# A change to a kernel

A Trainium2 kernel in raw Bass. Each change is traced through the code before it is run; then its result is given, and at the end why.

## The inputs

From the reference program:

~~~python
kernel_name = 'mk_cond_seq_d4_seqx_r2_b2d2cf'
~~~

The reference program's inputs, by name, type and shape:

~~~text
x: float32 [16, 512, 512]
condB_dt: float32 [16]
itok_B_34_63: int32 [16]
fside_Bx16xSxS_0: float32 [16, 16, 512, 512]
itok_B_0_15: int32 [16]
condB_theta: float32 [16]
condB_phi: float32 [16]
mask_Bx1xSxS_bk0: bool [16, 1, 512, 512]
L0_cond_A_grid: float32 [2, 512, 512]
L0_cond_B_grid: float32 [3, 512, 512]
L1_cond_W_ada: float32 [512, 1024]
L1_cond_b_ada: float32 [1024]
L1_cond_Wq: float32 [512, 512]
L1_cond_bq: float32 [512]
L1_cond_Wk: float32 [512, 512]
L1_cond_bk: float32 [512]
L1_cond_Wv: float32 [512, 512]
L1_cond_bv: float32 [512]
L1_cond_Wo: float32 [512, 512]
L1_cond_bo: float32 [512]
L1_cond_W1: float32 [512, 2048]
L1_cond_b1: float32 [2048]
L1_cond_W2: float32 [2048, 512]
L1_cond_b2: float32 [512]
L1_cond_g2: float32 [512]
L1_cond_beta2: float32 [512]
L2_cond_down_W: float32 [128, 512]
L2_cond_down_b: float32 [128]
L2_cond_up_W: float32 [512, 128]
L2_cond_up_b: float32 [512]
L2_cond_expert_W: float32 [16, 128, 128]
L2_cond_expert_b: float32 [16, 128]
L2_cond_domain_emb: float32 [16, 128]
L2_cond_ln_gamma: float32 [512]
L2_cond_ln_beta: float32 [512]
~~~

## The kernel

This version passes the check below. Parts that the changes do not touch are left out, as marked.

~~~python
from contextlib import ExitStack
import numpy as np
import concourse.bass as bass
from concourse import mybir
F32 = mybir.dt.float32
F32R = mybir.dt.float32r
BF16 = mybir.dt.bfloat16
U8 = mybir.dt.uint8
I32 = mybir.dt.int32
ALU = mybir.AluOpType
ACT = mybir.ActivationFunctionType
P = 128
B, S, D = 16, 512, 512
NH, DH = 16, 32
FF = 2048
A, E = 128, 16
TB = S // P
KB = D // P
G = NH * DH // P
HG = P // DH
NF = FF // P
EPS = 1e-5
QSCALE = float(DH) ** -0.5
MASKED = -3.0e38
MIN_START = 1.0e30
MAGIC = 12582912.0
# ... lines 27 to 38 stand in the diff
        self.eng, self.sem, self.base, self.n = eng, sem, base, 0
    def mark(self, ins):
        ins.then_inc(self.sem, 1)
        self.n += 1
    def sync(self):
        self.eng.wait_ge(self.sem, self.base + self.n)
    def __call__(self, ins):
        self.mark(ins)
        self.sync()
# ... lines 48 to 72 left out
def field_step(nc, x, A_grid, B_grid, dt, x1):
    R = S // P
    with ExitStack() as ctx:
        sb = lambda name, shape, t=F32: ctx.enter_context(nc.sbuf_tensor(name, shape, t))
        sem = lambda name: ctx.enter_context(nc.semaphore(name))
# ... lines 78 to 92 left out
        dve_step = sem("dve_step")
# ... lines 94 to 96 left out
        STEPS = 24
# ... lines 98 to 172 left out
def field_edges(nc, x, A_grid, B_grid, dt, x1):
    NE = 4
    with ExitStack() as ctx:
        sb = lambda name, shape, t=F32: ctx.enter_context(nc.sbuf_tensor(name, shape, t))
        sem = lambda name: ctx.enter_context(nc.semaphore(name))
# ... lines 178 to 183 left out
        with nc.Block() as block:
            @block.sync
            def _(sp):
                count = 0
# ... lines 188 to 239 left out
def prepare(nc, keep, step_id, domain, theta, phi, W_ada, b_ada, down_W, up_W, expert_W, expert_b, emb,
            freqs, lane, ada_rows, sel_rows, sel_turned):
    ident = keep["ident"]
    with ExitStack() as ctx:
        sb = lambda name, shape, t=F32: ctx.enter_context(nc.sbuf_tensor(name, shape, t))
        sem = lambda name: ctx.enter_context(nc.semaphore(name))
        bank = [ctx.enter_context(nc.psum_tensor(f"prep_bank{i}", [P, 512], F32)) for i in range(4)]
# ... lines 247 to 261 left out
        turn = sb("turn", [P, 2, B])
# ... lines 263 to 400 left out
def layers(nc, keep, x1, mask, bias, ada_rows, sel_turned, Wq, bq, Wk, bk, Wv, bv, Wo, bo, W1, b1, W2, b2, g2, beta2,
           down_b, up_b, gamma, beta, out):
    ident, scal, down, up_T = keep["ident"], keep["scal"], (keep["down_hi"], keep["down_lo"]), keep["up_T"]
    with ExitStack() as ctx:
        sb = lambda name, shape, t=F32: ctx.enter_context(nc.sbuf_tensor(name, shape, t))
        sem = lambda name: ctx.enter_context(nc.semaphore(name))
        bank = [ctx.enter_context(nc.psum_tensor(f"bank{i}", [P, 512], F32)) for i in range(8)]
        proj, score, turned, context, turns = bank[0:2], bank[2:4], bank[4:6], bank[6], bank[6:8]
        ff_sum = bank[2:6]
        col = {n: sb(f"{n}_col", [P, w]) for n, w in (("bq", G), ("bk", G), ("bv", G), ("b1", NF), ("g2", KB), ("beta2", KB), ("down_b", 1))}
        row = {n: sb(f"{n}_row", [P, D]) for n in ("bo", "b2", "up_b", "gamma", "beta")}
        minus_half = sb("minus_half", [P, TB])
        scale_row, shift_row = sb("scale_row", [P, D]), sb("shift_row", [P, D])
# ... lines 414 to 420 stand in the diff
        stats, agg, fence = sb("stats", [P, TB, 6]), sb("agg", [P, TB, 2]), sb("fence", [P, 8])
        var, rstd = sb("var", [P, TB]), sb("rstd", [P, TB])
        V = sb("V", [P, TB, D])
        Vg = sb("Vg", [P, HG, TB, DH])
        wide = sb("wide", [P, 2, 512])
        parts = sb("parts", [P, 4, 512], F32R)
        stack = sb("stack", [P, HG, 2, 512], F32R)
        prob = [sb(f"prob{j}", [P, TB, S]) for j in range(HG)]
        low, total, inv = (sb(n, [P, 16]) for n in ("low", "total", "inv"))
        probT = sb("probT", [P, TB, S])
        ctxT = sb("ctxT", [P, G, S])
        gel = sb("gel", [P, 2, 512])
# ... lines 433 to 436 left out
        consts_in, half_set = sem("consts_in"), sem("half_set")
        x_in, ada_in, mask_in, sel_in = sem("x_in"), sem("ada_in"), sem("mask_in"), sem("sel_in")
        raw_in = [sem(f"raw_in{s}") for s in range(4)]
        bias_in = [[sem(f"bias_in{j}_{h}") for h in range(2)] for j in range(HG)]
        stack_in = [sem(f"stack_in{j}") for j in range(HG)]
# ... lines 442 to 449 stand in the diff
        v_copied, vg_copied = sem("v_copied"), sem("vg_copied")
        qk_hi, qk_lo = sem("qk_hi"), sem("qk_lo")
        bias_masked, score_full, scored, exped, inverted, normed = (sem(n) for n in ("bias_masked", "score_full", "scored", "exped", "inverted", "normed"))
        probT_full, probT_copied, pv_done, ctx_copied = (sem(n) for n in ("probT_full", "probT_copied", "pv_done", "ctx_copied"))
        ctx_hi, ctx_lo = sem("ctx_hi"), sem("ctx_lo")
        z2_ready, res_biased, geled, g_hi, g_lo, ff2_done = (sem(n) for n in ("z2_ready", "res_biased", "geled", "g_hi", "g_lo", "ff2_done"))
        y_ready, y_biased, hid_wide, hid_ready, mixed, out_ready = (sem(n) for n in ("y_ready", "y_biased", "hid_wide", "hid_ready", "mixed", "out_ready"))
        rows_of = lambda t, b: t[bass.ds(b, 1)].rearrange("o (t p) c -> p (o t) c", p=P)
        bcast = lambda t: t[:].unsqueeze(1).to_broadcast([P, TB, D])
        weight = lambda s, h: w[s][:, h, :].rearrange("p (k n) -> p k n", k=8)
        def chunk_item(b, i, c):
            i, c = (i + 1, c - 4) if c >= 4 else (i, c)
            s = (c + 2) % 4
            return s, ITEMS[s] * b + F_ITEM[s] + i
# ... lines 464 to 470 stand in the diff
                for signal in stack_in:
                    sp.sem_inc(signal, 64)
                for n, src, wd in (("bq", bq, G), ("bk", bk, G), ("bv", bv, G), ("b1", b1, NF), ("g2", g2, KB), ("beta2", beta2, KB), ("down_b", down_b, 1)):
                    sp.dma_start(col[n][:], src.rearrange("(k p) -> p k", p=P), allow_slow_non_contiguous=True).then_inc(consts_in, 16)
                for n, src in (("bo", bo), ("b2", b2), ("up_b", up_b), ("gamma", gamma), ("beta", beta)):
                    sp.dma_start(row[n][:], src.partition_broadcast(P)).then_inc(consts_in, 16)
                def load_weight(s, count, first, second):
                    sp.wait_ge(w_hi[s], count + START)
                    sp.wait_ge(w_lo[s], count + START)
                    for dst, src in (first, second):
# ... lines 481 to 489 stand in the diff
                    src = bias[bass.ds(b, 1), bass.ds(HG * g + j, 1)].rearrange("o h (t p) k -> p (o h t) k", p=P)
                    for h in range(2):
                        sp.dma_start(prob[j][:, 2 * h:2 * h + 2, :], src[:, 2 * h:2 * h + 2, :]).then_inc(bias_in[j][h], 16)
                def load_stack(b, g, j):
                    for quad, (q, step) in enumerate(((0, 2), (1, 1), (0, 3), (1, 2))):
                        sp.dma_start(stack[DH * quad:DH * (quad + 1), j, :, :].bitcast(F32),
                                     parts[DH * j:DH * (j + 1), q:q + step + 1:step, :].bitcast(F32)).then_inc(stack_in[j], 16)
                def group(b, g):
                    n = 4 * b + g
                    sp.wait_ge(probT_full, 16 * n + 4 + START)
                    load_bias(b, g + 1, 0)
                    sp.wait_ge(qk_hi, 2 * n + 4)
                    sp.wait_ge(qk_lo, 2 * n + 4)
                    for j in range(HG):
                        if j == 3:
                            sp.wait_ge(probT_full, 16 * n + 8 + START)
                            load_bias(b, g + 1, 1)
                        if j:
                            sp.wait_ge(score_full, 16 * n + 4 * j + 4)
                        load_stack(b, g + 1, j)
                    for j in (2, 3):
                        sp.wait_ge(probT_full, 16 * n + 4 * j + 4 + START)
                        load_bias(b, g + 1, j)
# ... lines 513 to 555 stand in the diff
                pool.wait_ge(half_set, 1)
                pool.wait_ge(consts_in, 16 * 12)
                def split_lo(s, count):
                    pool.wait_ge(w_hi[s], count + 1 + START)
                    pool.tensor_tensor(w[s][:, 1, :], w_raw[s], w[s][:, 0, :].bitcast(F32), ALU.subtract).then_inc(w_lo[s], 1)
# ... lines 561 to 594 stand in the diff
                    split_lo(*chunk_item(b, 0, 2))
# ... lines 596 to 607 stand in the diff
                    act.wait_ge(raw_in[s], 32 * (count + 1))
                    act.activation(w[s][:, 0, :], w_raw[s], ACT.Copy).then_inc(w_hi[s], 1)
                def turn_hi_from(b, n, src, k):
                    act.activation(xT[0][:, k, :], src, ACT.Copy).then_inc(turn_hi, 1)
# ... lines 612 to 616 left out
                def group(b, g, first, last):
                    n = 4 * b + g
                    for i in range(16):
                        m = 16 * n + i
                        act.wait_ge(probT_full, m + 1 + START)
                        act.wait_ge(pv_done, (64 * b if first and i < 4 else m - 3) + START)
                        act.activation(probT[:, i % 4, :], turned[i % 2][:], ACT.Copy).then_inc(probT_copied, 1)
# ... lines 624 to 657 stand in the diff
                        exp(b, 64 * b + m, m)
                    group(b, 0, True, False)
                    with act.Fori(1, G - 1) as g:
                        group(b, g, False, False)
                    group(b, G - 1, False, True)
                    for g in range(G):
                        if g == 0:
                            act.wait_ge(ctx_copied, NH * b + NH + START)
                        act.activation(xT[0][:, g, :], ctxT[:, g, :], ACT.Copy).then_inc(ctx_hi, 1)
                    act.wait_ge(score_full, 64 * (b + 1))
                    for c in range(2):
                        split_hi(*chunk_item(b, 0, c))
                    act.wait_ge(proj_full[1], FILLS * b + FILL_O + 2 + START)
# ... lines 671 to 674 left out
                    def chunk(i, c, last):
                        f, s = 4 * i + c, c % 2
                        act.wait_ge(proj_read[s], FILLS * b + FILL_F + 2 * i + c // 2 + 1 + START)
                        act.wait_ge(g_lo, NF * b + f - 1 + START)
                        act.activation(gel[:, s, :], wide[:, s, :], ACT.Gelu_apprx_sigmoid).then_inc(geled, 1)
                        act.wait_ge(geled, NF * b + f + 1)
                        act.wait_ge(ff2_done, NF * b + f - 1 + START)
                        act.activation(parts[:, 2 * s, :], gel[:, s, :], ACT.Copy).then_inc(g_hi, 1)
                        if not (last and c):
                            act.wait_ge(ff2_done, NF * b + f + START)
                            split_hi(*chunk_item(b, i, c + 3))
                    with act.Fori(0, NF // 4 - 1) as i:
                        for c in range(4):
# ... lines 688 to 698 stand in the diff
            @block.tensor
            def _(t):
                def split_product(dst, stat, mov, ks, start, stop):
                    n, count = 0, 3 * len(ks)
                    for k in ks:
                        for hs, hm in ((0, 0), (0, 1), (1, 0)):
                            mm = t.matmul(dst, stat(hs, k), mov(hm, k), start=start and n == 0, stop=stop and n == count - 1)
# ... lines 706 to 729 stand in the diff
                    if qb == 0:
                        t.wait_ge(stack_in[j], 64 * (4 * b + g + 1) + 64)
                    t.matmul(score[mm % 2][:], stack[:, j, 0, qb * P:(qb + 1) * P], stack[:, j, 1, :], start=True, stop=True) \
                        .then_inc(score_full, 1)
                def pv(b, m, mm, vals):
# ... lines 735 to 739 left out
                    t.matmul(context[DH * j:DH * (j + 1), :], Vg[:, j, kb, :], probT[:, kb, :], start=kb == 0, stop=kb == TB - 1,
                             tile_position=(0, DH * j)).then_inc(pv_done, 1)
                def group(b, g, first, last):
                    n = 4 * b + g
                    for i in range(16):
# ... lines 745 to 749 left out
                        for q in range(TB):
                            mm = t.transpose(turned[i % 2][:, q * P:(q + 1) * P], prob[j][:, q, kb * P:(kb + 1) * P], ident[:])
                        mm.then_inc(probT_full, 1)
# ... lines 753 to 772 stand in the diff
                    with t.Fori(1, G - 1) as g:
                        group(b, g, False, False)
                    group(b, G - 1, False, True)
                    for mm in (14, 15):
                        pv(b, 64 * b + 48 + mm, mm, None)
                    t.wait_ge(ctx_hi, G * b + G)
# ... lines 779 to 785 stand in the diff
                    t.wait_ge(turn_lo, TURNS * b + 2 * KB + START)
                    def ff1(i, c):
                        s, count = chunk_item(b, i, c)
                        t.wait_ge(w_lo[s], count + 1 + START)
                        t.wait_ge(proj_read[c % 2], FILLS * b + FILL_F + 2 * i + c // 2 + START)
                        split_product(proj[c % 2][:], lambda h, k: weight(s, h)[:, k, :], lambda h, k: xT[h][:, k, :], range(KB), True, True) \
                            .then_inc(proj_full[c % 2], 1)
                    def ff2(i, c, start, stop):
                        s, _ = chunk_item(b, i, c)
                        t.wait_ge(g_lo, NF * b + 4 * i + c + 1 + START)
                        for q in range(TB):
                            mm = split_product(ff_sum[q][:], lambda h, _: parts[:, 2 * (c % 2) + h, q * P:(q + 1) * P],
                                               lambda h, _: w[s][:, h, 512:1024], range(1), start, stop)
                        mm.then_inc(ff2_done, 1)
# ... lines 800 to 803 left out
                    with t.Fori(1, NF // 4) as i:
# ... lines 805 to 809 left out
                    ff2(NF // 4 - 1, 3, False, True)
                    t.wait_ge(y_ready, b + 1)
                    for k in range(KB):
                        turn(b, 2 * KB + k, tok, k)
# ... lines 814 to 852 stand in the diff
                    else:
                        ins = v.tensor_scalar(wide[:, 0, :], proj[0][:], bias_col, QSCALE, ALU.add, ALU.mult)
                    ins.then_inc(proj_read[c], 1)
                def qk_lo_part(b, g, c):
                    v.wait_ge(qk_hi, 8 * b + 2 * g + c + 1)
                    v.tensor_tensor(parts[:, 2 * c + 1, :], wide[:, c, :], parts[:, 2 * c, :].bitcast(F32), ALU.subtract).then_inc(qk_lo, 1)
# ... lines 859 to 865 left out
                def await_scores(n, i):
                    v.wait_ge(score_full, 16 * n + i + 1)
                    if i % 2 == 0:
                        v.wait_ge(bias_masked, 8 * n + i // 2 + 1 + START)
# ... lines 870 to 881 left out
                def group(b, g, first, last):
                    n = 4 * b + g
                    for i in range(16):
# ... lines 885 to 894 left out
                            take_context(b, g if i > 2 else g - 1, (i - 6) // 4 % 4)
                        if i == 3:
                            copy_v(b, g, 3, 16 * n)
# ... lines 898 to 925 stand in the diff
                        copy_v(b, 0, j, 64 * b)
                    for i in range(6):
                        await_scores(4 * b, i)
# ... lines 929 to 935 left out
                    with v.Fori(1, G - 1) as g:
                        group(b, g, False, False)
                    group(b, G - 1, False, True)
                    take_context(b, G - 1, 3)
                    for g in range(G):
# ... lines 941 to 969 stand in the diff
                        ins = v.tensor_tensor(tok[:, q, :], ff_sum[q][:], res[:, q, :], ALU.add)
                    ins.then_inc(y_ready, 1)
                    for k in range(KB):
                        turn_lo_part(b, 2 * KB + k, k, turns[k % 2][:])
                    v.wait_ge(proj_full[0], FILLS * b + FILL_L2 + 1 + START)
# ... lines 975 to 992 stand in the diff
                    sines = tok[:].rearrange("p t (q c) -> p (t q) c", c=4)
                    for h in range(2):
                        link.mark(v.tensor_scalar(sines[:, :, 2 * h:2 * h + 2], quads[:, :, 2 * h:2 * h + 2], cur[:, 4 + 2 * h:5 + 2 * h], None, ALU.mult))
                    link.sync()
                    for h in range(2):
                        for c in range(2):
                            a, o = 2 * h + c, 2 * h + 1 - c
                            ins = v.scalar_tensor_tensor(quads[:, :, a], quads[:, :, a], cur[:, 3 + 2 * h:4 + 2 * h], sines[:, :, o],
                                                         ALU.mult, ALU.add if c == 0 else ALU.subtract)
                            if a < 3:
                                link.mark(ins)
                    ins.then_inc(out_ready, 1)
                    link.sync()
                    assert link.n == STEPS, link.n
def program(nc, x, dt, step_id, bias, domain, theta, phi, mask, A_grid, B_grid, W_ada, b_ada, Wq, bq, Wk, bk, Wv, bv,
            Wo, bo, W1, b1, W2, b2, g2, beta2, down_W, down_b, up_W, up_b, expert_W, expert_b, emb, gamma, beta,
            freqs, lane, identity, out):
    x1 = nc.dram_tensor("x1", [B, S, D], F32).ap()
    ada_rows = nc.dram_tensor("ada_rows", [B, 2 * D], F32).ap()
# ... lines 1012 to 1016 left out
        sb = lambda name, shape, t=F32: ctx.enter_context(nc.sbuf_tensor(name, shape, t))
# ... lines 1018 to 1059 left out
~~~

## The check

Each version is built for the chip and then run in the instruction-level simulator with its race detector on. The run must end, and the outputs must be finite and agree with the reference within bounds. A version can fail by a data race, a semaphore race, a deadlock, NaN or inf, wrong values, a read of memory that it has not written, or a refusal by the build. The simulator fills memory that was never written with NaN and refuses most reads of bytes that still belong to an earlier tile. The race detector takes semaphore waits and drains, with what follows from them, as order. Queue order serves between TensorE's matmuls and transposes, except in the row-tile case below; on another engine it does not order a compute instruction's write after an earlier compute instruction's read, whatever the distance. It also counts as data races, when nothing orders them, two engines on one PSUM bank and 32-partition quadrant, reads included; two matmuls from different row tiles of one tiling mode into one bank and quadrant; and two Pool instructions in which different Q7 cores both read or both write the same 16 partitions, the cores being counted from each operand's start partition. A wait on an engine's compute instruction covers its earlier compute instructions. Most reads of SBUF or PSUM bytes last written under another tensor's name are refused, padding included.

## Change 1, to the kernel above

~~~diff
--- before.py
+++ after.py
@@ -27,12 +27,13 @@
 PI = float(np.pi)
 TWO_PI = (6.28125, 0.0019340515136718750, 1.2556659146713e-06)
 FILLS = 19
-FILL_V, FILL_QK, FILL_O, FILL_F, FILL_L2, FILL_UP = 0, 2, 6, 8, 16, 17
-ITEMS = (10, 6, 4, 4)
-W0_V, W0_QK, W0_O = 0, 1, 5
+FILL_QK0, FILL_V, FILL_QK, FILL_O, FILL_F, FILL_L2, FILL_UP = 0, 1, 2, 6, 8, 16, 17
+ITEMS = (9, 6, 5, 4)
+W0_V, W0_QK, W0_O = 0, 0, 4
 W1_V, W1_O = 0, 1
-F_ITEM = (6, 2, 0, 0)
-START = 2
+W2_QK0 = 0
+F_ITEM = (5, 2, 1, 0)
+START = 4
 TURNS = 12
 class Link:
     def __init__(self, eng, sem, base=0):
@@ -414,7 +415,7 @@
         mask8, mask_add = sb("mask8", [P, TB, S], U8), sb("mask_add", [P, TB, S], BF16)
         sel_T = sb("sel_T", [A, A])
         cur = sb("cur", [P, 8])
-        tok_in = sb("tok_in", [P, TB, D])
+        xin = sb("xin", [P, TB, D])
         tok = sb("tok", [P, TB, D])
         res = sb("res", [P, TB, D])
         xT = [sb(f"xT{h}", [P, KB, S], F32R) for h in range(2)]
@@ -442,8 +443,8 @@
         out_done = sem("out_done")
         dve_step = sem("dve_step")
         var_ready, rstd_ready = sem("var_ready"), sem("rstd_ready")
-        x_used, tok_ready, mask_ready = sem("x_used"), sem("tok_ready"), sem("mask_ready")
-        tok_biased = sem("tok_biased")
+        tok_ready, mask_ready = sem("tok_ready"), sem("mask_ready")
+        xin_biased = sem("xin_biased")
         w_hi, w_lo = [sem(f"w_hi{s}") for s in range(4)], [sem(f"w_lo{s}") for s in range(4)]
         turn_full, turn_hi, turn_lo, turn_wide = sem("turn_full"), sem("turn_hi"), sem("turn_lo"), sem("turn_wide")
         proj_full, proj_read = [sem(f"proj_full{s}") for s in range(2)], [sem(f"proj_read{s}") for s in range(2)]
@@ -464,7 +465,7 @@
         with nc.Block() as block:
             @block.sync
             def _(sp):
-                for signal in (*w_hi, *w_lo, *proj_full, *proj_read, probT_full, x_used, tok_ready, mask_ready, mixed, ff2_done,
+                for signal in (*w_hi, *w_lo, *proj_full, *proj_read, probT_full, tok_ready, mask_ready, mixed, ff2_done,
                                vg_copied, pv_done, g_lo, turn_lo, scored, probT_copied, ctx_copied, bias_masked, out_ready):
                     sp.sem_inc(signal, START)
                 sp.sem_inc(out_done, 16)
@@ -481,9 +482,9 @@
                         sp.dma_start(dst, src).then_inc(raw_in[s], 16)
                 raw = lambda s, h: w_raw[s][:, 512 * h:512 * h + 512]
                 blocks = lambda s, h: raw(s, h).rearrange("p (k n) -> p k n", k=4)
-                def load_qk(b, g):
-                    load_weight(0, ITEMS[0] * b + W0_QK + g, *(
-                        (blocks(0, h), t[:, bass.ds(P * g, P)].rearrange("(k p) n -> p k n", p=P)) for h, t in ((0, Wq), (1, Wk))))
+                def load_qk(s, count, g):
+                    load_weight(s, count, *(
+                        (blocks(s, h), t[:, bass.ds(P * g, P)].rearrange("(k p) n -> p k n", p=P)) for h, t in ((0, Wq), (1, Wk))))
                 def load_rows(s, count, t, k):
                     load_weight(s, count, *((raw(s, h), t[P * (k + h):P * (k + h + 1), :]) for h in range(2)))
                 def load_bias(b, g, j):
@@ -513,43 +514,50 @@
                 def load_chunk(s, count, f):
                     load_weight(s, count, (blocks(s, 0), W1[:, bass.ds(P * f, P)].rearrange("(k p) n -> p k n", p=P)),
                                 (raw(s, 1), W2[bass.ds(P * f, P), :]))
-                with sp.Fori(0, B) as b:
-                    sp.wait_ge(probT_full, 64 * b + START)
-                    for j in range(2):
-                        load_bias(b, 0, j)
-                    sp.wait_ge(x_used, b + START)
-                    sp.dma_start(tok_in[:], rows_of(x1, b)).then_inc(x_in, 16)
-                    sp.wait_ge(tok_ready, b + START)
-                    sp.dma_start(scale_row[:], ada_rows[bass.ds(b, 1), 0:D].rearrange("o c -> (o c)").partition_broadcast(P)).then_inc(ada_in, 16)
-                    sp.dma_start(shift_row[:], ada_rows[bass.ds(b, 1), D:2 * D].rearrange("o c -> (o c)").partition_broadcast(P)).then_inc(ada_in, 16)
+                def load_input(b, batch):
+                    sp.dma_start(xin[:], rows_of(x1, batch)).then_inc(x_in, 16)
+                    for part, dst in enumerate((scale_row, shift_row)):
+                        sp.dma_start(dst[:], ada_rows[bass.ds(batch, 1), part * D:(part + 1) * D].rearrange("o c -> (o c)").partition_broadcast(P)) \
+                            .then_inc(ada_in, 16)
                     sp.wait_ge(mask_ready, b + START)
-                    sp.dma_start(mask8[:], mask[bass.ds(b, 1), 0].rearrange("o (t p) k -> p (o t) k", p=P)).then_inc(mask_in, 16)
+                    sp.dma_start(mask8[:], mask[bass.ds(batch, 1), 0].rearrange("o (t p) k -> p (o t) k", p=P)).then_inc(mask_in, 16)
+                def load_first_weights(b):
+                    load_qk(2, ITEMS[2] * b + W2_QK0, 0)
                     load_rows(0, ITEMS[0] * b + W0_V, Wv, 0)
                     load_rows(1, ITEMS[1] * b + W1_V, Wv, 2)
-                    for j in range(2, HG):
-                        load_bias(b, 0, j)
-                    load_qk(b, 0)
+                load_input(0, 0)
+                load_first_weights(0)
+                for j in range(HG):
+                    load_bias(0, 0, j)
+                with sp.Fori(0, B) as b:
+                    following = (b + 1) % B
                     sp.wait_ge(mixed, b + START)
                     sp.dma_start(sel_T[:], sel_turned[bass.ds(b, 1)].rearrange("o a c -> a (o c)")).then_inc(sel_in, 16)
-                    load_qk(b, 1)
+                    load_qk(0, ITEMS[0] * b + W0_QK + 1, 1)
                     load_rows(1, ITEMS[1] * b + W1_O, Wo, 2)
-                    sp.wait_ge(ff2_done, NF * b + START)
                     sp.wait_ge(qk_hi, 8 * b + 2)
                     sp.wait_ge(qk_lo, 8 * b + 2)
                     for j in range(HG):
                         load_stack(b, 0, j)
-                    load_qk(b, 2)
+                    load_qk(0, ITEMS[0] * b + W0_QK + 2, 2)
                     group(b, 0)
-                    load_qk(b, 3)
+                    load_qk(0, ITEMS[0] * b + W0_QK + 3, 3)
                     group(b, 1)
                     load_rows(0, ITEMS[0] * b + W0_O, Wo, 0)
                     group(b, 2)
                     sp.wait_ge(vg_copied, NH * (b + 1) + START)
                     for c in range(4):
                         load_chunk(*chunk_item(b, 0, c), c)
-                    with sp.Fori(1, NF // 4) as i:
+                    for s in range(2):
+                        sp.wait_ge(proj_read[s], FILLS * b + FILL_O + 2 + START)
+                    load_input(b + 1, following)
+                    for i in range(1, NF // 4):
                         for c in range(4):
                             load_chunk(*chunk_item(b, i, c), 4 * i + c)
+                        sp.wait_ge(probT_full, 64 * (b + 1) + START)
+                        for j in ((0,), (1, 2), (3,))[i - 1]:
+                            load_bias(following, 0, j)
+                    load_first_weights(b + 1)
             @block.gpsimd
             def _(pool):
                 pool.memset(minus_half[:], -0.5).then_inc(half_set, 1)
@@ -561,34 +569,30 @@
                 def root(count):
                     pool.wait_ge(var_ready, count)
                     pool.tensor_tensor(rstd[:], var[:], minus_half[:], ALU.pow).then_inc(rstd_ready, 1)
-                def add_mask(b, g, j):
-                    for h in range(2):
+                def add_mask(b, g, j, halves=(0, 1)):
+                    for h in halves:
                         pool.wait_ge(bias_in[j][h], 16 * (4 * b + g + 1))
                         half = prob[j][:, 2 * h:2 * h + 2, :]
                         pool.tensor_tensor(half, half, mask_add[:, 2 * h:2 * h + 2, :], ALU.add).then_inc(bias_masked, 1)
                 def group(b, g):
-                    for j in (2, 3):
-                        add_mask(b, g, j)
                     add_mask(b, g + 1, 0)
                     split_lo(0, ITEMS[0] * b + W0_QK + g + 2)
-                    add_mask(b, g + 1, 1)
+                    for j in (1, 2, 3):
+                        add_mask(b, g + 1, j)
+                root(1)
+                split_lo(2, W2_QK0)
+                split_lo(0, W0_V)
+                split_lo(1, W1_V)
+                pool.wait_ge(mask_ready, 1 + START)
+                for j in range(HG):
+                    add_mask(0, 0, j)
                 with pool.Fori(0, B) as b:
-                    split_lo(0, ITEMS[0] * b + W0_V)
-                    root(3 * b + 1)
-                    split_lo(1, ITEMS[1] * b + W1_V)
-                    pool.wait_ge(mask_ready, b + 1 + START)
-                    add_mask(b, 0, 0)
-                    split_lo(0, ITEMS[0] * b + W0_QK)
-                    add_mask(b, 0, 1)
                     pool.wait_ge(turn_full, TURNS * b + KB)
-                    pool.tensor_tensor(tok[:], tok[:], bcast(row["bo"]), ALU.add).then_inc(tok_biased, 1)
+                    pool.tensor_tensor(xin[:], xin[:], bcast(row["bo"]), ALU.add).then_inc(xin_biased, 1)
                     split_lo(0, ITEMS[0] * b + W0_QK + 1)
+                    split_lo(1, ITEMS[1] * b + W1_O)
                     for g in range(G - 1):
                         group(b, g)
-                        if g == 0:
-                            split_lo(1, ITEMS[1] * b + W1_O)
-                    for j in (2, 3):
-                        add_mask(b, G - 1, j)
                     for c in range(2):
                         split_lo(*chunk_item(b, 0, c))
                     root(3 * b + 2)
@@ -596,12 +600,20 @@
                     pool.wait_ge(z2_ready, b + 1)
                     pool.tensor_tensor(res[:], res[:], bcast(row["b2"]), ALU.add).then_inc(res_biased, 1)
                     split_lo(*chunk_item(b, 0, 3))
-                    with pool.Fori(1, NF // 4) as i:
-                        for c in range(4):
-                            split_lo(*chunk_item(b, i, c))
+                    for c in range(4):
+                        split_lo(*chunk_item(b, 1, c))
+                    pool.wait_ge(mask_ready, b + 2 + START)
+                    for f in range(8, NF):
+                        split_lo(*chunk_item(b, f // 4, f % 4))
+                        add_mask(b + 1, 0, (f - 8) // 2, (f % 2,))
+                        if f == 10:
+                            root(3 * b + 3)
+                    split_lo(2, ITEMS[2] * (b + 1) + W2_QK0)
+                    split_lo(0, ITEMS[0] * (b + 1) + W0_V)
                     pool.wait_ge(y_ready, b + 1)
                     pool.tensor_tensor(res[:], tok[:], bcast(row["up_b"]), ALU.add).then_inc(y_biased, 1)
-                    root(3 * b + 3)
+                    split_lo(1, ITEMS[1] * (b + 1) + W1_V)
+                    root(3 * b + 4)
             @block.scalar
             def _(act):
                 def split_hi(s, count):
@@ -624,34 +636,39 @@
                         if not (last and i + 5 >= 16):
                             exp(b, m + 5, i + 5)
                         if i in (2, 3) and not last:
-                            q_hi(b, g + 1, i - 2)
+                            q_hi(b, g + 1, i - 2, FILL_QK + g + 1)
                         if i == 8 and not last:
                             act.wait_ge(proj_full[1], FILLS * b + FILL_QK + g + 2 + START)
                             split_hi(0, ITEMS[0] * b + W0_QK + g + 2)
-                def q_hi(b, g, c):
+                def q_hi(b, g, c, fill):
                     if c == 0:
                         for j in range(HG):
                             act.wait_ge(stack_in[j], 64 * (4 * b + g) + 64)
-                    act.wait_ge(proj_read[c], FILLS * b + FILL_QK + g + 1 + START)
+                    act.wait_ge(proj_read[c], FILLS * b + fill + 1 + START)
                     act.activation(parts[:, 2 * c, :], wide[:, c, :], ACT.Copy).then_inc(qk_hi, 1)
-                with act.Fori(0, B) as b:
+                def split_first(b):
+                    split_hi(2, ITEMS[2] * b + W2_QK0)
+                    split_hi(0, ITEMS[0] * b + W0_V)
+                def split_last(b):
                     act.wait_ge(ff2_done, NF * b + START)
-                    split_hi(0, ITEMS[0] * b + W0_V)
                     split_hi(1, ITEMS[1] * b + W1_V)
+                def input_parts(b):
                     for k in range(KB):
                         act.wait_ge(turn_full, TURNS * b + k + 1)
                         if k == 0:
-                            act.wait_ge(proj_full[0], FILLS * b + START)
+                            act.wait_ge(proj_full[0], FILLS * b - (FILLS - FILL_L2 - 1) + START)
                         turn_hi_from(b, k, turns[k % 2][:], k)
+                    for c in range(2):
+                        q_hi(b, 0, c, FILL_QK0)
                     act.wait_ge(vg_copied, NH * b + START)
                     for t in range(TB):
                         act.wait_ge(proj_full[t % 2], FILLS * b + FILL_V + t // 2 + 1 + START)
                         act.activation(V[:, t, :], proj[t % 2][:], ACT.Copy).then_inc(proj_read[t % 2], 1)
-                    act.wait_ge(proj_full[1], FILLS * b + FILL_QK + START)
-                    split_hi(0, ITEMS[0] * b + W0_QK)
-                    for c in range(2):
-                        q_hi(b, 0, c)
-                    act.wait_ge(proj_full[1], FILLS * b + FILL_QK + 1 + START)
+                split_first(0)
+                split_last(0)
+                input_parts(0)
+                with act.Fori(0, B) as b:
+                    act.wait_ge(proj_full[1], FILLS * b + FILL_V + 2 + START)
                     split_hi(0, ITEMS[0] * b + W0_QK + 1)
                     split_hi(1, ITEMS[1] * b + W1_O)
                     for m in range(5):
@@ -688,11 +705,15 @@
                             chunk(i, c, False)
                     for c in range(4):
                         chunk(NF // 4 - 1, c, True)
+                        if c == 3:
+                            split_first(b + 1)
                     for k in range(KB):
                         act.wait_ge(turn_full, TURNS * b + 2 * KB + k + 1)
                         turn_hi_from(b, 2 * KB + k, turns[k % 2][:], k)
+                    split_last(b + 1)
                     act.wait_ge(hid_wide, b + 1)
                     act.activation(gel[:, 0, :], wide[:, 0, :], ACT.Gelu).then_inc(hid_ready, 1)
+                    input_parts(b + 1)
                     act.wait_ge(out_ready, b + 1 + START)
                     act.dma_start(rows_of(out, b), res[:]).then_inc(out_done, 16)
                 act.wait_ge(out_done, 16 * B + 16)
@@ -706,24 +727,34 @@
                             n += 1
                     return mm
                 def turn(b, n, src, k):
-                    t.wait_ge(turn_lo, (TURNS * b + n - 1 if n else TURNS * b) + START)
+                    t.wait_ge(turn_lo, TURNS * b + n - 1 + START)
                     for q in range(TB):
                         mm = t.transpose(turns[k % 2][:, q * P:(q + 1) * P], src[:, q, k * P:(k + 1) * P], ident[:])
                     mm.then_inc(turn_full, 1)
                 def v_weight(h, k):
                     return w[k // 2][:, h, 512 * (k % 2):512 * (k % 2) + 512]
-                def rows_product(b, fill, x_sem, weights_ready):
+                def rows_product(b, fill):
                     for q in range(TB):
                         t.wait_ge(proj_read[q % 2], FILLS * b + fill + q // 2 + START)
                         split_product(proj[q % 2][:], lambda h, k: xT[h][:, k, q * P:(q + 1) * P], v_weight, range(KB), True, True) \
                             .then_inc(proj_full[q % 2], 1)
-                def qk(b, g, c):
-                    t.wait_ge(proj_read[c], FILLS * b + FILL_QK + g + START)
+                def qk(b, c, fill, s, count):
+                    t.wait_ge(proj_read[c], FILLS * b + fill + START)
                     if c == 0:
-                        t.wait_ge(w_hi[0], ITEMS[0] * b + W0_QK + g + 1 + START)
-                        t.wait_ge(w_lo[0], ITEMS[0] * b + W0_QK + g + 1 + START)
-                    split_product(proj[c][:], lambda h, k: weight(0, h)[:, KB * c + k, :], lambda h, k: xT[h][:, k, :], range(KB), True, True) \
+                        t.wait_ge(w_lo[s], count + 1 + START)
+                    split_product(proj[c][:], lambda h, k: weight(s, h)[:, KB * c + k, :], lambda h, k: xT[h][:, k, :], range(KB), True, True) \
                         .then_inc(proj_full[c], 1)
+                def input_turn(b, k):
+                    if k == 0:
+                        t.wait_ge(tok_ready, b + 1 + START)
+                    turn(b, k, xin, k)
+                def input_products(b):
+                    t.wait_ge(turn_lo, TURNS * b + KB + START)
+                    for c in range(2):
+                        qk(b, c, FILL_QK0, 2, ITEMS[2] * b + W2_QK0)
+                    t.wait_ge(w_lo[0], ITEMS[0] * b + W0_V + 1 + START)
+                    t.wait_ge(w_lo[1], ITEMS[1] * b + W1_V + 1 + START)
+                    rows_product(b, FILL_V)
                 def score_block(b, m, mm, g):
                     j, qb = (mm % 16) // 4, mm % 4
                     t.wait_ge(scored, (m - 1 if not isinstance(g, int) or g or mm >= 2 else 64 * b) + START)
@@ -753,20 +784,14 @@
                         if not (last and i + 6 >= 16):
                             score_block(b, m + 6, i + 6, g + (i + 6) // 16 if not first or i + 6 >= 16 else 0)
                         if not last and i in (0, 1):
-                            qk(b, g + 1, i)
+                            qk(b, i, FILL_QK + g + 1, 0, ITEMS[0] * b + W0_QK + g + 1)
                         if not (first and i < 2):
                             head = 4 * n + (i - 2) // 4
                             pv(b, m - 2, (i - 2) % 16, (head + 1, NH * b if first else head - 3))
+                for k in range(KB):
+                    input_turn(0, k)
+                input_products(0)
                 with t.Fori(0, B) as b:
-                    t.wait_ge(tok_ready, b + 1 + START)
-                    for k in range(KB):
-                        turn(b, k, tok, k)
-                    t.wait_ge(w_lo[0], ITEMS[0] * b + W0_V + 1 + START)
-                    t.wait_ge(w_lo[1], ITEMS[1] * b + W1_V + 1 + START)
-                    t.wait_ge(turn_lo, TURNS * b + KB + START)
-                    rows_product(b, FILL_V, None, None)
-                    qk(b, 0, 0)
-                    qk(b, 0, 1)
                     for m in range(6):
                         score_block(b, 64 * b + m, m, 0)
                     group(b, 0, True, False)
@@ -779,7 +804,7 @@
                     t.wait_ge(ctx_lo, G * b + G)
                     t.wait_ge(w_lo[0], ITEMS[0] * b + W0_O + 1 + START)
                     t.wait_ge(w_lo[1], ITEMS[1] * b + W1_O + 1 + START)
-                    rows_product(b, FILL_O, None, None)
+                    rows_product(b, FILL_O)
                     t.wait_ge(z2_ready, b + 1)
                     for k in range(KB):
                         turn(b, KB + k, tok, k)
@@ -814,39 +839,55 @@
                     t.wait_ge(turn_lo, TURNS * b + 3 * KB + START)
                     split_product(proj[0][:], lambda h, k: down[h][:, k, :], lambda h, k: xT[h][:, k, :], range(KB), True, True) \
                         .then_inc(proj_full[0], 1)
+                    for k in range(2):
+                        input_turn(b + 1, k)
                     t.wait_ge(hid_ready, b + 1)
                     t.wait_ge(sel_in, 16 * (b + 1))
                     t.matmul(proj[1][:], sel_T[:], gel[:, 0, :], start=True, stop=True).then_inc(proj_full[1], 1)
+                    for k in range(2, KB):
+                        input_turn(b + 1, k)
                     t.wait_ge(mixed, b + 1 + START)
                     for q in range(TB):
                         t.wait_ge(proj_read[q % 2], FILLS * b + FILL_UP + q // 2 + START)
                         t.matmul(proj[q % 2][:], wide[:, 1, q * P:(q + 1) * P], up_T[:], start=True, stop=True).then_inc(proj_full[q % 2], 1)
+                    input_products(b + 1)
             @block.vector
             def _(v):
-                STEPS = 46
+                STEPS, FIRST_STEPS = 53, 20
                 v.wait_ge(consts_in, 16 * 12)
-                def normalise(link, b, n, src, dst, done):
+                def variances(link, src):
                     for q in range(TB):
                         link.mark(v.bn_stats(stats[:, q, :], src[:, q, :]))
+                    aggregate(link)
+                def aggregate(link):
                     link.sync()
                     link.mark(v.tensor_copy(fence[:, 7:8], stats[:, TB - 1, 0:1]))
                     for q in range(TB):
                         link.mark(v.bn_aggr(agg[:, q, :], stats[:, q, :]))
                     link.sync()
                     v.tensor_scalar(var[:], agg[:, :, 1], EPS, None, ALU.add).then_inc(var_ready, 1)
-                    v.wait_ge(rstd_ready, 3 * b + n)
-                    for q in range(TB):
-                        ins = v.tensor_scalar(dst[:, q, :], src[:, q, :], agg[:, q, 0:1], rstd[:, q:q + 1], ALU.subtract, ALU.mult)
-                        if q == TB - 1 and done is not None:
-                            ins.then_inc(done, 1)
-                        else:
-                            link.mark(ins)
-                    link.sync()
+                def normalise(dst, src, q):
+                    return v.tensor_scalar(dst[:, q, :], src[:, q, :], agg[:, q, 0:1], rstd[:, q:q + 1], ALU.subtract, ALU.mult)
+                def number_mask(b):
+                    v.wait_ge(mask_in, 16 * (b + 1))
+                    v.wait_ge(bias_masked, 32 * b + START)
+                    v.tensor_scalar(mask_add[:], mask8[:], MASKED, None, ALU.mult).then_inc(mask_ready, 1)
+                def adapt(link, b, q, root):
+                    if q == 0:
+                        v.wait_ge(rstd_ready, root)
+                        v.wait_ge(ada_in, 32 * (b + 1))
+                    link(normalise(xin, xin, q))
+                    link(v.tensor_tensor(xin[:, q, :], xin[:, q, :], scale_row[:], ALU.mult))
+                    ins = v.tensor_tensor(xin[:, q, :], xin[:, q, :], shift_row[:], ALU.add)
+                    if q == TB - 1:
+                        ins.then_inc(tok_ready, 1)
+                    else:
+                        link.mark(ins)
                 def turn_lo_part(b, n, k, src):
                     v.wait_ge(turn_hi, TURNS * b + n + 1)
                     v.tensor_tensor(xT[1][:, k, :], src, xT[0][:, k, :].bitcast(F32), ALU.subtract).then_inc(turn_lo, 1)
-                def qk_wide(b, g, c):
-                    v.wait_ge(proj_full[c], FILLS * b + FILL_QK + g + 1 + START)
+                def qk_wide(b, g, c, fill):
+                    v.wait_ge(proj_full[c], FILLS * b + fill + 1 + START)
                     bias_col = col["bk" if c else "bq"][:, bass.ds(g, 1)]
                     if c:
                         ins = v.tensor_scalar(wide[:, 1, :], proj[1][:], bias_col, None, ALU.add)
@@ -898,28 +939,28 @@
                         elif i % 4 == 3 and not last:
                             copy_v(b, g + 1, i // 4 - 1, 16 * n + i - 3)
                         if not last and i in (2, 3):
-                            qk_wide(b, g + 1, i - 2)
+                            qk_wide(b, g + 1, i - 2, FILL_QK + g + 1)
                         if not last and i in (4, 5):
                             qk_lo_part(b, g + 1, i - 4)
+                def first_qk(b):
+                    for c in range(2):
+                        qk_wide(b, 0, c, FILL_QK0)
+                    for c in range(2):
+                        qk_lo_part(b, 0, c)
+                link = Link(v, dve_step)
+                number_mask(0)
+                v.wait_ge(x_in, 16)
+                variances(link, xin)
+                for q in range(TB):
+                    adapt(link, 0, q, 1)
+                for k in range(KB):
+                    turn_lo_part(0, k, k, turns[k % 2][:])
+                first_qk(0)
+                assert link.n == FIRST_STEPS, link.n
                 with v.Fori(0, B) as b:
-                    link = Link(v, dve_step, STEPS * b)
-                    v.wait_ge(mask_in, 16 * (b + 1))
-                    v.wait_ge(bias_masked, 32 * b + START)
-                    v.tensor_scalar(mask_add[:], mask8[:], MASKED, None, ALU.mult).then_inc(mask_ready, 1)
+                    link = Link(v, dve_step, STEPS * b + FIRST_STEPS)
                     v.wait_ge(out_ready, b + START)
                     link(v.tensor_copy(cur[:], scal[:, bass.ds(b, 1), :].rearrange("p o c -> p (o c)")))
-                    v.wait_ge(x_in, 16 * (b + 1))
-                    normalise(link, b, 1, tok_in, tok_in, None)
-                    v.wait_ge(ada_in, 32 * (b + 1))
-                    v.tensor_tensor(tok[:], tok_in[:], bcast(scale_row), ALU.mult).then_inc(x_used, 1)
-                    v.wait_ge(x_used, b + 1 + START)
-                    v.tensor_tensor(tok[:], tok[:], bcast(shift_row), ALU.add).then_inc(tok_ready, 1)
-                    for k in range(KB):
-                        turn_lo_part(b, k, k, turns[k % 2][:])
-                    for c in range(2):
-                        qk_wide(b, 0, c)
-                    for c in range(2):
-                        qk_lo_part(b, 0, c)
                     v.wait_ge(proj_read[0], FILLS * b + FILL_V + 2 + START)
                     v.wait_ge(proj_read[1], FILLS * b + FILL_V + 2 + START)
                     for j in range(3):
@@ -941,29 +982,44 @@
                         v.wait_ge(ctx_hi, G * b + g + 1)
                         v.tensor_tensor(xT[1][:, g, :], ctxT[:, g, :], xT[0][:, g, :].bitcast(F32), ALU.subtract).then_inc(ctx_lo, 1)
                     v.wait_ge(out_done, 16 * b + 16)
-                    v.wait_ge(tok_biased, b + 1)
+                    v.wait_ge(xin_biased, b + 1)
                     for q in range(TB):
                         v.wait_ge(proj_full[q % 2], FILLS * b + FILL_O + q // 2 + 1 + START)
-                        v.tensor_tensor(res[:, q, :], proj[q % 2][:], tok[:, q, :], ALU.add).then_inc(proj_read[q % 2], 1)
+                        v.tensor_tensor(res[:, q, :], proj[q % 2][:], xin[:, q, :], ALU.add).then_inc(proj_read[q % 2], 1)
                     for s in range(2):
                         v.wait_ge(proj_read[s], FILLS * b + FILL_O + 2 + START)
-                    normalise(link, b, 2, res, tok, z2_ready)
+                    variances(link, res)
+                    v.wait_ge(rstd_ready, 3 * b + 2)
+                    for q in range(TB):
+                        ins = normalise(tok, res, q)
+                        if q < TB - 1:
+                            link.mark(ins)
+                    ins.then_inc(z2_ready, 1)
                     for k in range(KB):
                         v.wait_ge(turn_full, TURNS * b + KB + k + 1)
                         v.tensor_scalar(wide[:, k % 2, :], turns[k % 2][:], col["g2"][:, k:k + 1], col["beta2"][:, k:k + 1], ALU.mult, ALU.add) \
                             .then_inc(turn_wide, 1)
                         v.wait_ge(turn_wide, KB * b + k + 1)
                         turn_lo_part(b, KB + k, k, wide[:, k % 2, :])
-                    def widen(i, s):
-                        v.wait_ge(proj_full[s], FILLS * b + FILL_F + i + 1 + START)
-                        v.tensor_scalar(wide[:, s, :], proj[s][:], col["b1"][:, bass.ds(2 * i + s, 1)], None, ALU.add).then_inc(proj_read[s], 1)
-                    def gelu_lo(i, s):
-                        v.wait_ge(g_hi, NF * b + 2 * i + s + 1)
-                        v.tensor_tensor(parts[:, 2 * s + 1, :], gel[:, s, :], parts[:, 2 * s, :].bitcast(F32), ALU.subtract).then_inc(g_lo, 1)
-                    with v.Fori(0, NF // 2) as i:
-                        for s in range(2):
-                            widen(i, s)
-                            gelu_lo(i, s)
+                    def widen(f):
+                        v.wait_ge(proj_full[f % 2], FILLS * b + FILL_F + f // 2 + 1 + START)
+                        v.tensor_scalar(wide[:, f % 2, :], proj[f % 2][:], col["b1"][:, f:f + 1], None, ALU.add).then_inc(proj_read[f % 2], 1)
+                    def gelu_lo(f):
+                        v.wait_ge(g_hi, NF * b + f + 1)
+                        v.tensor_tensor(parts[:, 2 * (f % 2) + 1, :], gel[:, f % 2, :], parts[:, 2 * (f % 2), :].bitcast(F32), ALU.subtract).then_inc(g_lo, 1)
+                    for f in range(NF):
+                        widen(f)
+                        gelu_lo(f)
+                        if f == 3:
+                            number_mask(b + 1)
+                        if f == 4:
+                            v.wait_ge(x_in, 16 * (b + 2))
+                        if 4 <= f < 8:
+                            link.mark(v.bn_stats(stats[:, f - 4, :], xin[:, f - 4, :]))
+                        if f == 7:
+                            aggregate(link)
+                        if f >= 8 and f % 2:
+                            adapt(link, b + 1, (f - 8) // 2, 3 * b + 3)
                     v.wait_ge(ff2_done, NF * b + NF + START)
                     v.wait_ge(res_biased, b + 1)
                     for q in range(TB):
@@ -975,18 +1031,27 @@
                     v.tensor_scalar(wide[:, 0, :], proj[0][:], col["down_b"][:, 0:1], None, ALU.add).then_inc(proj_read[0], 1)
                     v.wait_ge(proj_read[0], FILLS * b + FILL_L2 + 1 + START)
                     v.sem_inc(hid_wide, 1)
+                    for k in range(2):
+                        turn_lo_part(b + 1, k, k, turns[k % 2][:])
                     v.wait_ge(hid_ready, b + 1)
                     v.wait_ge(proj_full[1], FILLS * b + FILL_L2 + 1 + START)
                     v.tensor_scalar(wide[:, 1, :], proj[1][:], cur[:, 0:1], cur[:, 2:3], ALU.mult, ALU.add).then_inc(proj_read[1], 1)
                     v.wait_ge(proj_read[1], FILLS * b + FILL_L2 + 1 + START)
                     v.scalar_tensor_tensor(wide[:, 1, :], gel[:, 0, :], cur[:, 1:2], wide[:, 1, :], ALU.mult, ALU.add).then_inc(mixed, 1)
+                    for k in range(2, KB):
+                        turn_lo_part(b + 1, k, k, turns[k % 2][:])
                     v.wait_ge(y_biased, b + 1)
                     for q in range(TB):
                         v.wait_ge(proj_full[q % 2], FILLS * b + FILL_UP + q // 2 + 1 + START)
                         v.tensor_tensor(res[:, q, :], proj[q % 2][:], res[:, q, :], ALU.add).then_inc(proj_read[q % 2], 1)
                     for s in range(2):
                         v.wait_ge(proj_read[s], FILLS * b + FILL_UP + 2 + START)
-                    normalise(link, b, 3, res, res, None)
+                    variances(link, res)
+                    first_qk(b + 1)
+                    v.wait_ge(rstd_ready, 3 * b + 4)
+                    for q in range(TB):
+                        link.mark(normalise(res, res, q))
+                    link.sync()
                     link(v.tensor_tensor(res[:], res[:], bcast(row["gamma"]), ALU.mult))
                     link(v.tensor_tensor(res[:], res[:], bcast(row["beta"]), ALU.add))
                     quads = res[:].rearrange("p t (q c) -> p (t q) c", c=4)
~~~

### Trace

1. Hunks in order.
 - Constants: QK0 becomes fill 0, V fills 1 and 2; `ITEMS = (9, 6, 5, 4)`; `START` 2 to 4.
 - Tensors and semaphores: `tok_in` becomes `xin`, same shape; `x_used` goes; `xin_biased` replaces `tok_biased`.
 - SP: `load_input`, `load_first_weights` and the first biases move to a prologue and to the tail of each batch; `following = (b + 1) % B`; a static chunk loop.
 - Pool: masks regrouped; next batch's masks, splits and roots move into the FF phase.
 - ScalarE: `split_first`, `split_last`, `input_parts` for b+1.
 - TensorE: `input_turn` and `input_products` for b+1 at the batch end.
 - VectorE: `adapt`, `number_mask`, `first_qk`, static FF loop, `STEPS, FIRST_STEPS = 53, 20`.

2. Counts. Slot 0 holds V at 0, QK1..3 at 1..3, O at 4 and chunks at 5..8, which is 9. Slot 1 holds V, O and four chunks, 6. Slot 2 holds QK0 and four chunks, 5. Slot 3 holds 4. Fills: QK0 0, V 1-2, QK1..3 at 3-5, O 6-7, F 8-15, L2 16, UP 17-18, total 19. These match.

3. Link steps. The prologue has 4 `bn_stats`, 1 fence copy, 4 `bn_aggr` and 3·4−1 = 11 in `adapt`, so 20. A batch has 1 (`cur`) + 9 + 3 + 9 + 11 + 9 + 4 + 2 + 2 + 3 = 53. Both assertions hold.

4. Roots. `var_ready` reaches 1 in the prologue, then 3b+2 (res), 3b+3 (xin at f = 7) and 3b+4 (last res). Pool calls `root` with the same numbers in the same order. VectorE waits for `rstd_ready` before each later `var` write, and Pool's wait on `var_ready` covers VectorE's earlier reads of `rstd`. Could `adapt` at f = 9 deadlock on `root(3 * b + 3)`, which Pool runs after `split_lo` of f = 10? That split needs `w_hi` from ScalarE's chunk 7, which needs ff2 through 6, hence `g_lo` only through f = 6. The bias for j = 1 follows the load of f = 11, which needs only the splits of f = 7. No cycle.

5. Input buffers. `load_input(b + 1, following)` writes `xin`, `scale_row` and `shift_row` after `proj_read[s]` reaches `FILL_O + 2`. VectorE's `res` additions carry those increments; they follow `xin_biased`, and Pool's addition follows `turn_full`, so the transposes are over too. `mask8` waits for `mask_ready` b+1+START, the conversion of batch b. `number_mask(b + 1)` waits for `bias_masked` 32(b+1)+START, all 32 half additions of batch b. Closed.

6. Biases. `load_bias(following, 0, j)` waits for `probT_full` 64(b+1)+START, so every transpose out of `prob` has finished. Masks are still added in g, j, h order, so the wait in `await_scores` keeps its meaning. At the last trip `following` is 0, and the loaded values are masked but not scored.

7. PSUM and `xT`. `input_turn(b + 1, 0)` waits for `turn_lo` 12(b+1)−1, so transpose 10, the previous user of `turns[0]`, has been read by both engines. k = 1 waits for 12(b+1). ScalarE overwrites `xT[0]` only after `proj_full[0]` reaches 19(b+1)−2+START = 19b+17+START, the L2 product. For b = 0 the value is 2, already passed with START 4. The UP matmuls read `wide` and `up_T`, not `xT`. `input_products` waits for all four `turn_lo`, which also protects bank 6 before `pv`.

8. Parts, stack and wide. `q_hi` for b+1 follows `split_last(b + 1)`, whose `act.wait_ge(ff2_done, NF * b + START)` with b+1 covers all ff2 of batch b. The removed SP wait on `ff2_done` before `load_stack` is replaced through `qk_hi`, and ScalarE had waited for `score_full` 64(b+1). `wide[:, 1]` is rewritten by `first_qk` after the UP `proj_full` waits, `wide[:, 0]` after `hid_ready`. Closed.

9. Weight slots at the FF tail. Which matmuls last read `w[2]` and `w[0]` before `split_first(b + 1)` rewrites them? `chunk_item` gives s = (c+2) % 4: f = 12 uses slot 2, f = 13 slot 3, f = 14 slot 0, f = 15 slot 1. So `split_hi(0, ITEMS[0] * b + W0_V)` must follow ff2 of f = 14, which reads `w[s][:, h, 512:1024]` with s = 0.

10. ScalarE's waits before that write. `split_first` follows `chunk(NF // 4 - 1, 3, True)`, f = 15. There `act.wait_ge(ff2_done, NF * b + f - 1 + START)` asks for 14 completions in the batch, ff2 of f = 0..13. The wait for f, 15 completions, stands under `if not (last and c):` and is skipped for c = 3. `split_hi` itself waits only on `raw_in[s]`, then writes all of `w[s][:, 0, :]`. Slot 2 (f = 12) is covered by the count of 14; slot 0 (f = 14) needs 15.

11. Can another edge carry ff2 of f = 14?
 - `raw_in[0]`: SP's `load_weight` waits for `w_hi[0]` and `w_lo[0]`, the splits of f = 14, which precede its products. SP's other tail waits are `probT_full` and slot 2's splits.
 - `g_lo` in the chunk asks for f = 13; `geled` is ScalarE's own.
 - `proj_read[1]` for f = 15 comes from `widen(15)`, after `proj_full[1]` from ff1 of f = 15. A wait on that matmul covers TensorE's earlier instructions, so the question is whether ff2(14) precedes ff1(15). The loop lines are left out. The retained waits speak: with ff2(f−1) ahead of ff1(f), the chunk's waits on f−1 and f ff2 completions would both be implied by `proj_read`. They fit a pipeline issuing ff1(f) before ff2(f−1), ending in the lone printed `ff2(NF // 4 - 1, 3, False, True)`. In that order the edge covers ff2 only through 13.

12. The old code placed `act.wait_ge(ff2_done, NF * b + START)` ahead of `split_hi(0, ITEMS[0] * b + W0_V)`. The change puts that wait in `split_last`, after `split_first`. So ScalarE's write of `w[0][:, 0, :]` and TensorE's reads of it for ff2(14) are unordered. Pool's `split_lo(0, ITEMS[0] * (b + 1) + W0_V)` waits only for `w_hi[0]`, so its write of `w[0][:, 1, :]` has the same gap. The Trainium skill's architecture page states that engines run in parallel and order themselves only through semaphores, so elapsed time does not close this. It arises already at b = 0.

13. Remaining places. `split_last` writes `w[1]` (f = 15) after all 16 ff2, so it is safe. `tok` sine reads are covered by the `out_ready` wait at the next batch. `V` is rewritten after `vg_copied` for all heads. New operands are SBUF tensors on Pool and PSUM reads on VectorE or ScalarE, all legal. Whether `(b + 1) % B` lowers for a loop value is not decided by the printed lines.

14. Weighing. Counts, roots, masks, PSUM banks and input buffers close. One gap remains: slot 0 is refilled one ff2 completion too early, in the first batch, independent of timing. Values may well come out right, but the detector would report unordered accesses. The doubt is the unseen ff1/ff2 order, which the retained waits point against. The forecast is a data race on `w[0]`.

Verdict before the run: it fails with a data race (chance of passing: 13 in 100).

### Result

The version failed with a data race.

~~~text
RaceCondition: Single-core race (core 0)
WRITE(w0) without proper synchronization with prior op READ(w0) which is PE instruction #1050, but this WRITE is only synchronized with PE instructions through #1038.
Prior Instruction I-3983 :  PE Matmult out=[dt.float32@bank5_set:[[512, 128], [1, 512]]] in=[dt.float32r@w0_set+512:[[2048, 128], [1, 512]], dt.float32r@parts_set+896:[[2048, 128], [1, 128]]] start_tensor_calc=False stop_tensor_calc=False tile_size=(128, 128) tile_position=(0, 0)  update:S[ff2_done]++1
Current Instruction I-2608 : ACT Activation wait:S[raw_in0]>=R[Activation_tmp_2605] out=[dt.float32r@w0_set:[[2048, 128], [1, 1024]]] in=[dt.float32@w_raw0_set:[[1024, 128], [1, 1024]], 0, 1, 0] func=ActivationFunctionType.Copy  update:S[w_hi0]++1
~~~

## Trying a fix

Steps 9 to 12 found it. READ(w0), PE #1050, is the last product of ff2 for f = 14: bank5 is q = 3, parts+896 its low part. The ACT write is `split_hi` of slot 0; its PE order ends at #1038, 12 products short. It needs completion 15.

~~~diff
--- before.py
+++ after.py
@@ -649,4 +649,5 @@
                 def split_first(b):
                     split_hi(2, ITEMS[2] * b + W2_QK0)
+                    act.wait_ge(ff2_done, NF * b - 1 + START)
                     split_hi(0, ITEMS[0] * b + W0_V)
                 def split_last(b):
~~~

For b+1 the wait asks for 15 of the batch's completions, so f = 14 has been read; Pool's low split inherits that through `w_hi[0]`. For b = 0 it asks for 3, below START. Completion 15 needs only `g_lo` of f = 14, so no cycle appears. Slot 2 already has its 14 and slot 1 its 16. The remaining risk is another race hidden by the first report, in moved next-batch work or left-out lines. Chance of passing: 83 in 100.

The patched version passed the check.

The pass confirms that the count of 15 closes the race, with no second fault behind it; the patched version was not run on a chip. The patch cures the fault and gives up only the overlap of slot 0's split with ff2 of f = 14. "needs only `g_lo` of f = 14" is too narrow: in queue order ff1 of f = 15 comes first, with its own waits, already met when ScalarE gets there.

## Why change 1 failed

A write that refills a weight slot must be ordered after the last matmul that reads the slot, and across engines only semaphore waits and drains, with what follows from them, give that order. Before the change, `act.wait_ge(ff2_done, NF * b + START)` stood ahead of the first refill and covered all 16 ff2 of the previous batch, so both slot 0 and slot 1 were protected. The wait and slot arithmetic come from the code. The Trainium skill's architecture page says engines run in parallel and synchronise only by semaphores, calling unsynchronised access a real hazard, so a chip could compute with replaced weights (not run).

The trace in hindsight. Steps 9, 10 and 12 decided it, and they hold. Step 11 leaned on left-out loop lines for the order of ff1(15) and ff2(14). The message bears its reading out: the write was ordered only up to just before the 12 matmuls of ff2(14). Step 13's doubt over `(b + 1) % B` is settled too, since the program was built and ran. Step 12's second gap, Pool's `split_lo` on `w[0][:, 1, :]`, is not in the patched version, because its `w_hi[0]` wait now follows the new `ff2_done` wait.

To carry over. When a refill of rotating weight slots is moved ahead of the wait that guarded several slots together, find for each slot its last reader and compare the completion count the writer has waited for with the count that reader needs, allowing for waits skipped on the last trip and for any other wait that already implies that the reader has completed.
